# A change to a kernel

A Trainium2 kernel in raw Bass. Each change is traced through the code before it is run; then its result is given, and at the end why.

## The inputs

From the reference program:

~~~python
kernel_name = 'mk_xattn_ffn_d2_seqx_r4_1cfae7'
~~~

The reference program's inputs, by name, type and shape:

~~~text
x: float32 [4, 512, 512]
ctx_1024: float32 [4, 512, 256]
L0_xattn_Wq: float32 [128, 256]
L0_xattn_bq: float32 [128]
L0_xattn_Wk: float32 [128, 256]
L0_xattn_bk: float32 [128]
L0_ffn_w_router: float32 [512]
L0_ffn_wq: float32 [512, 2048]
L0_ffn_bq: float32 [2048]
L0_ffn_wk: float32 [512, 1024]
L0_ffn_bk: float32 [1024]
L0_ffn_wv: float32 [512, 1024]
L0_ffn_bv: float32 [1024]
L0_ffn_wo: float32 [2048, 512]
L0_ffn_w_gate: float32 [512, 2048]
L0_ffn_w_up: float32 [512, 2048]
L0_ffn_w_down: float32 [2048, 512]
L0_ffn_ln1_w: float32 [512]
L0_ffn_ln2_w: float32 [512]
L1_xattn_Wq: float32 [512, 512]
L1_xattn_bq: float32 [512]
L1_xattn_Wk: float32 [256, 512]
L1_xattn_bk: float32 [512]
L1_xattn_Wv: float32 [256, 512]
L1_xattn_bv: float32 [512]
L1_xattn_Wkv_dca: float32 [256, 1024]
L1_xattn_bkv_dca: float32 [1024]
L1_xattn_qn_w: float32 [32]
L1_xattn_qn_b: float32 [32]
L1_xattn_kn_w: float32 [32]
L1_xattn_kn_b: float32 [32]
L1_xattn_kn_dca_w: float32 [32]
L1_xattn_kn_dca_b: float32 [32]
L1_xattn_Wo: float32 [512, 512]
L1_xattn_bo: float32 [512]
L1_ffn_gate_w: float32 [512, 32]
L1_ffn_w_gate: float32 [32, 512, 352]
L1_ffn_w_up: float32 [32, 512, 352]
L1_ffn_w_down: float32 [32, 352, 512]
L1_ffn_sw_gate: float32 [512, 704]
L1_ffn_sw_up: float32 [512, 704]
L1_ffn_sw_down: float32 [704, 512]
~~~

## The kernel

This version passes the check below. Parts that the changes do not touch are left out, as marked.

~~~python
import math
from contextlib import ExitStack
import numpy as np
import concourse.bass as bass
from concourse import mybir
F32 = mybir.dt.float32
F32R = mybir.dt.float32r
I32 = mybir.dt.int32
U32 = mybir.dt.uint32
ALU = mybir.AluOpType
ACT = mybir.ActivationFunctionType
AX = mybir.AxisListType
P = 128
B, S, D = 4, 512, 512
TOK = B * S
NT = TOK // P
JT = S // P
CC = D // P
# ... lines 19 to 22 left out
def sbuf(nc, stack, name, shape, dt=F32):
    return stack.enter_context(nc.sbuf_tensor(name, shape, dt))
def far_sbuf(nc, stack, name, shape, dt=F32):
    return stack.enter_context(nc.sbuf_tensor(name, shape, dt, side="right"))
def sems(nc, c, prefix, names):
    made = [nc.alloc_semaphore(prefix + n) for n in names.split()]
    c.of_stage += made
    return made
# ... lines 31 to 37 left out
    def __init__(self, eng, sem, base=0):
        self.eng, self.sem, self.n, self.base = eng, sem, 0, base
# ... lines 40 to 80 left out
def map_attention(nc, c):
    with ExitStack() as stack:
# ... lines 83 to 121 left out
        def _(dve):
# ... lines 123 to 148 left out
            def add(b, j):
                dve.wait_ge(mixed, b * JT + j + 1)
                row = c.X[:, b * JT + j, :]
# ... lines 152 to 277 left out
def token_choice_ffn(nc, c):
# ... lines 279 to 287 left out
    with ExitStack() as kept:
        slot_hot_T = sbuf(nc, kept, "b_slot_hot_T", [P, NT, P])
        picked = sbuf(nc, kept, "b_picked", [P, GROUPS, D])
# ... lines 291 to 312 left out
        with ExitStack() as stack:
            hs = sbuf(nc, stack, "b_hs", [P, NT, D])
# ... lines 315 to 323 left out
            ones = sbuf(nc, stack, "b_ones", [B, S])
# ... lines 325 to 468 left out
        with ExitStack() as stack:
# ... lines 470 to 484 left out
            scored, max_ready, exp_ready, prob_ready, prob_turned, probT_ready, valued, oT_ready, out_ready, added = sems(
                nc, c, "b_", "scored max_ready exp_ready prob_ready prob_turned probT_ready valued oT_ready out_ready added")
            wo_loaded = [wo_even, wo_odd]
            turn_ready, masked, inverted = sems(nc, c, "b_", "turn_ready masked inverted")
# ... lines 489 to 510 left out
            def _(dve):
# ... lines 512 to 536 left out
                def a_head(h, par, first=False, last_head=False):
# ... lines 538 to 548 left out
                    nc.vector.tensor_tensor(flat, flat, rsum[:].unsqueeze(2).broadcast_to((P, QH * GROUPS, SLOTS)),
                                            ALU.mult).then_inc(prob_ready, 1)
# ... lines 551 to 564 left out
            def _(act):
                rms_act(act)
                with act.Fori(0, KVH) as h:
                    act.wait_ge(qk_turned, h + 1)
                    nc.scalar.copy(qT[:].rearrange("p q s -> p (q s)"), c.bank[2][:])
                    nc.scalar.copy(kT[:], c.bank[3][:, 0:SLOTS]).then_inc(qkT_ready, 1)
# ... lines 571 to 581 left out
                    nc.scalar.copy(oT[:], c.bank[2][:]).then_inc(oT_ready, 1)
            @block.tensor
            def _(pe):
# ... lines 585 to 594 left out
                def out(h, par, loads, first=False):
                    pe.wait_ge(oT_ready, h + 1)
                    pe.wait_ge(wo_loaded[par], loads * 16)
# ... lines 598 to 645 left out
        with ExitStack() as stack:
# ... lines 647 to 652 left out
            gated, upped, silu_ready, mid_ready, mid_turned, midT_ready, out_ready = sems(
                nc, c, "b_", "gated upped silu_ready mid_ready mid_turned midT_ready mlp_ready")
            chain_dve, diff_ready, spread, landed = sems(nc, c, "b_", "chain3 diff_ready spread landed")
            piece_high, piece_low, hT_high_ready, hT_low_ready, midT_low_ready = sems(
# ... lines 657 to 720 left out
            def _(act):
                def high_of(*pieces):
                    for p in pieces:
# ... lines 724 to 727 left out
                        nc.scalar.copy(high[p % RING][:], raw[p % RAW][:]).then_inc(piece_high, 1)
                def silus(n):
                    act.wait_ge(gated, n + 1)
                    for g in range(GROUPS):
                        last = nc.scalar.activation(act_g[:, g, :], c.bank[g][:], ACT.Silu)
                    last.then_inc(silu_ready, 1)
                def copy_midT(n):
                    act.wait_ge(mid_turned, n + 1)
                    for g in range(GROUPS):
                        last = nc.scalar.copy(midT_high[:, g, :], c.bank[4 + g][:])
                    last.then_inc(midT_ready, 1)
# ... lines 739 to 741 left out
                nc.scalar.copy(hT_high[:], hT[:]).then_inc(hT_high_ready, 1)
# ... lines 743 to 816 left out
class Scores:
# ... lines 818 to 822 left out
        self.row = [gu_flat[:, n * 2 * S:(n + 1) * 2 * S].rearrange("p (a j d) -> p a j d", a=2, j=JT) for n in range(2)]
# ... lines 824 to 834 left out
        self.rows_loaded, self.turned, self.high_ready, self.exact_ready, self.low_ready = [made[2 * n:2 * n + 2] for n in range(5)]
# ... lines 836 to 849 left out
    def load_rows(self, sp, g):
        b, hc = g // (X_H * X_HD // P), g % (X_H * X_HD // P)
        for kind, name in enumerate(("d_xq", "d_xk")):
            sp.dma_start(self.row[kind][:, g % 2], self.c.dram[name][b, :, hc * P:(hc + 1) * P].rearrange("(j p) d -> p j d", p=P)).then_inc(
# ... lines 854 to 859 left out
    def split(self, act, g, kind):
# ... lines 861 to 863 left out
        self.nc.scalar.copy(self.high[kind][:, g % 3, :], self.first).then_inc(self.high_ready[kind], 1)
        if g >= 1:
            act.wait_ge(self.low_ready[kind], g)
        self.nc.scalar.copy(self.exact[kind][:], self.first).then_inc(self.exact_ready[kind], 1)
    def low_part(self, pool, g, kind):
        pool.wait_ge(self.exact_ready[kind], g + 1)
        pool.wait_ge(self.high_ready[kind], g + 1)
# ... lines 871 to 897 left out
def project_heads(nc, c):
    H, HD, LAST = X_H, X_HD, X_LAST
    MAIN = S - LAST
    SCALE = HD ** -0.5
    with ExitStack() as stack:
# ... lines 903 to 922 left out
        q_loaded, loaded, kv_loaded, affine_loaded, var_ready, rstd_ready, rows_ready, rows_turned, rowsT_ready, ctx_ready = sems(
            nc, c, "x_", "q_loaded loaded kv_loaded affine_loaded var_ready rstd_ready rows_ready rows_turned rowsT_ready ctx_ready")
        q_weights_ready, kv_weights_ready, q_done, kv_done, q_copied, k_copied, hvar_ready, hrstd_ready, squared, dve_chain = sems(
            nc, c, "x_", "q_weights_ready kv_weights_ready q_done kv_done q_copied k_copied hvar_ready hrstd_ready squared dve_chain")
        q_scaled, k_scaled, zeroed, stored_even, stored_odd, sel_loaded = sems(
# ... lines 928 to 936 left out
        def _(sp):
# ... lines 938 to 961 left out
            for b in range(B):
                for tile, name, ready in ((v[:, b % 2], "d_xv", k_copied), (q[b % 2][:], "d_xq", q_scaled), (k[b % 2][:], "d_xk", k_scaled)):
                    if b == B - 1 and ready is not k_copied:
                        continue
                    sp.wait_ge(ready, (b + 1) * (JT if ready is k_copied else 1))
# ... lines 967 to 995 left out
        def _(dve):
# ... lines 997 to 1004 left out
            def sum_squares(b, a):
                dve.wait_ge(squared, b * 2 + a + 1)
                chain.link(nc.vector.reduce_sum(hrstd[:, a, :], squares[:].rearrange("p j (h d) -> p (j h) d", d=HD), AX.X))
                nc.vector.tensor_scalar(hrstd[:, a, :], hrstd[:, a, :], 1.0 / HD, 1e-6, ALU.mult, ALU.add).then_inc(hvar_ready, 1)
# ... lines 1009 to 1071 left out
        def _(act):
            for b in range(B):
# ... lines 1074 to 1076 left out
                nc.scalar.copy(ctx_last[:, :, P - LAST:P], c.ctxT[:, b, :, MAIN:S]).then_inc(ctx_ready, 1)
# ... lines 1078 to 1144 left out
TOPK = 6
EG = 4
EPG = E_ // EG
M = 352
SLOT_TILES = TOK * TOPK // P + E_
ROUTED_TILES = SLOT_TILES - 1
SHARED_TILES = 2 * NT
# ... lines 1152 to 1157 stand in the diff
def hold_routing(nc, c, stack):
    c.hs = sbuf(nc, stack, "f_hs", [P, NT, ROW])
    c.mv = sbuf(nc, stack, "f_mv", [P, NT, 2])
    c.rstd = sbuf(nc, stack, "f_rstd", [P, NT])
# ... lines 1162 to 1165 left out
    c.earlier = sbuf(nc, stack, "f_earlier", [P, EG, EG])
# ... lines 1167 to 1199 left out
        self.earlier, self.iota = c.earlier, c.iota
# ... lines 1201 to 1246 left out
def context_attention(nc, c):
    H, HD, LAST = X_H, X_HD, X_LAST
# ... lines 1249 to 1255 left out
    with ExitStack() as stack:
# ... lines 1257 to 1266 left out
        ones = sbuf(nc, stack, "y_ones", [P, 2, HD])
# ... lines 1268 to 1275 left out
        const_loaded, w_loaded, zeros_set, zeros_stored, nmax_set, blank_set, v_even, v_odd = sems(
            nc, c, "y_", "const_loaded w_loaded zeros_set zeros_stored nmax_set blank_set v_even v_odd")
        nmax_turned, nmaxT_ready, exp_ready, added_two, added_three = sems(
            nc, c, "y_", "nmax_turned nmaxT_ready exp_ready added_two added_three")
        summed, sums_ready, inverted, scales_ready, main_valued, last_valued, main_scaled, last_scaled = sems(
            nc, c, "y_", "summed sums_ready inverted scales_ready main_valued last_valued main_scaled last_scaled")
        mixed, out_ready, added = sems(nc, c, "y_", "mixed out_ready added")
        stats_ready, var_ready, rstd_ready, rows_ready, rows_turned, rowsT_ready, gated, logitsT_ready, logits_turned, exped = sems(
            nc, c, "y_", "stats_ready var_ready rstd_ready rows_ready rows_turned rowsT_ready gated logitsT_ready logits_turned exped")
        choice_loaded, set_loaded, choice_chain, weighed = sems(nc, c, "y_", "choice_loaded set_loaded choice_chain weighed")
        k_squared, k_var_ready, k_rstd_ready, q_scaled, k_scaled, q_stored, k_stored = sems(
# ... lines 1287 to 1298 left out
        def _(sp):
# ... lines 1300 to 1307 left out
            sp.dma_start(ones[:], c.dram["i_ones"].rearrange("p (a k) -> p a k", a=2)).then_inc(const_loaded, 16)
# ... lines 1309 to 1316 left out
            for g in range(GROUPS):
# ... lines 1318 to 1328 left out
                for n in range(blanks * g // 12, blanks * (g + 1) // 12) if g < 12 else ():
                    sp.dma_start(blank[n], zeros[:].unsqueeze(1).broadcast_to((P, JT, ROW))).then_inc(zeros_stored, 16)
# ... lines 1331 to 1333 left out
                if 4 <= g < 12:
                    sp.dma_start(blank_y[LEAST + g - 4], zeros[:, 0:D].unsqueeze(1).broadcast_to((P, JT, D))).then_inc(zeros_stored, 16)
# ... lines 1336 to 1338 left out
            sp.dma_start(c.gu_in[:, :, 0:M], c.dram["L1_ffn_sw_gate"][:, 0:M].rearrange("(k p) n -> p k n", p=P)).then_inc(set_loaded, 16)
            sp.dma_start(c.gu_in[:, :, M:2 * M], c.dram["L1_ffn_sw_up"][:, 0:M].rearrange("(k p) n -> p k n", p=P)).then_inc(set_loaded, 16)
            sp.wait_ge(inverted, GROUPS)
            sp.dma_start(c.d_in[:, 0:2, :], c.dram["L1_ffn_sw_down"][0:2 * P, :].rearrange("(k p) n -> p k n", p=P)).then_inc(set_loaded, 16)
            sp.dma_start(c.d_in[0:M - 2 * P, 2, :], c.dram["L1_ffn_sw_down"][2 * P:M, :]).then_inc(set_loaded, 16)
# ... lines 1344 to 1391 left out
        def _(dve):
# ... lines 1393 to 1409 left out
            def scale_values(g, a):
                dve.wait_ge((main_valued, last_valued)[a], g + 1)
                nc.vector.tensor_tensor(scale[a][:], SECOND, scale[a][:], ALU.mult).then_inc((main_scaled, last_scaled)[a], 1)
# ... lines 1413 to 1425 left out
            def norm_row(t):
# ... lines 1427 to 1435 left out
                nc.vector.tensor_scalar(c.hs[:, t, 0:D], c.X[:, t, :], c.mv[:, t, 0:1], c.rstd[:, t:t + 1],
                                        ALU.subtract, ALU.mult).then_inc(rows_ready, 1)
            for g in range(GROUPS):
# ... lines 1439 to 1450 left out
                if g == 0:
# ... lines 1452 to 1454 left out
                    nc.vector.tensor_scalar(of, of, 1.0 / HD, 1e-6, ALU.mult, ALU.add).then_inc(k_var_ready, 1)
# ... lines 1456 to 1494 left out
            first.weigh().then_inc(weighed, 1)
# ... lines 1496 to 1500 left out
        def _(act):
            def copy_nmaxT(g):
                act.wait_ge(nmax_turned, g + 1)
                nc.scalar.copy(nmaxT[:], FIRST).then_inc(nmaxT_ready, 1)
# ... lines 1505 to 1525 left out
            def copy_rowsT(b):
# ... lines 1527 to 1531 left out
                for k in range(CC):
                    act.wait_ge(rows_turned, b * CC + k + 1)
                    nc.scalar.copy(rowsT[HELD[b]][k], c.bank[k]).then_inc(rowsT_ready, 1)
            def turn_of(n, of):
                act.wait_ge(gated, n + 1)
                nc.scalar.copy(c.logitsT[of, :], LOGITS_T[of, :]).then_inc(logitsT_ready, 1)
# ... lines 1538 to 1716 left out
def routed_ffn(nc, c):
    ME = 3
    cuts = [0, P, 2 * P, M]
    LAST_M = M - 2 * P
    HALF = NT // 2
    SECOND_SPLIT = 8
    with ExitStack() as stack:
        hs, gu_in, d_in, iota, part, steps_of = c.hs, c.gu_in, c.d_in, c.iota, c.part, c.steps_of
        hot, member, members_before = c.hot, c.member, c.members_before
        slots = sbuf(nc, stack, "f_slots", [P, TOPK, NT], U32)
        tile_set = sbuf(nc, stack, "f_tile_set", [1, P], I32)
        tiles_through = sbuf(nc, stack, "f_tiles_through", [1, E_ + TOPK], I32)
# ... lines 1729 to 1736 stand in the diff
        rowT_low = [sbuf(nc, stack, f"e_rowT_low{n}", [P, CC, P], F32R) for n in range(2)]
        silu = [sbuf(nc, stack, f"e_silu{n}", [P, M]) for n in range(2)]
        mid = [sbuf(nc, stack, f"e_mid{n}", [P, M]) for n in range(2)]
        midT_high = sbuf(nc, stack, "e_midT_high", [P, ME, P], F32R)
        midT_low = sbuf(nc, stack, "e_midT_low", [P, ME, P], F32R)
        spare = c.logitsT
        tri, expert_diag, tile_expert = spare[:, 0:P], spare[:, P:2 * P], spare[:, 2 * P:3 * P]
        slotsf = spare[:, 3 * P:3 * P + TOPK * NT].rearrange("p (k t) -> p k t", k=TOPK)
        place, work = [c.rowsT[:, n, :].rearrange("p (t e) -> p t e", t=NT) for n in range(2)]
# ... lines 1746 to 1750 left out
        through = sbuf(nc, stack, "r_through", [P, E_])
        first_slot = sbuf(nc, stack, "r_first_slot", [P, E_])
        expert_of = sbuf(nc, stack, "r_expert_of", [P, 1])
        small = sbuf(nc, stack, "r_small", [P, E_])
        members_ready, counted, expert_ready, expert_turned, dve_chain, slots_ready, table_ready, ones_set, tri_loaded = sems(
            nc, c, "r_", "members_ready counted expert_ready expert_turned dve_chain slots_ready table_ready ones_set tri_loaded")
# ... lines 1757 to 1765 stand in the diff
            nc, c, "e_", "row_turned blocks_turned rowT_high_ready rowT_low_ready gate_done up_done silu_ready mid_ready mid_turned")
        midT_high_ready, midT_low_ready, down_done, y_copied = sems(
            nc, c, "e_", "midT_high_ready midT_low_ready down_done y_copied")
        sorted_tiles = c.dram["d_sorted"].rearrange("(t p) d -> p t d", p=P)
        sorted_blocks = c.dram["d_sorted"].rearrange("(t n b) d -> b t n d", n=P // BLOCK, b=BLOCK)
# ... lines 1771 to 1784 stand in the diff
            def load(n, order, gate, up, down):
                sp.wait_ge(gate_split, n)
                sp.dma_start(gu_in[:, :, 0:M], gate.rearrange(order, p=P)).then_inc(gate_loaded, 16)
                sp.wait_ge(up_split, n)
                sp.dma_start(gu_in[:, :, M:2 * M], up.rearrange(order, p=P)).then_inc(up_loaded, 16)
                sp.wait_ge(down_split, n)
                sp.dma_start(d_in[:, 0:2, :], down[0:2 * P, :].rearrange("(k p) n -> p k n", p=P)).then_inc(down_loaded, 16)
                sp.dma_start(d_in[0:LAST_M, 2, :], down[2 * P:M, :]).then_inc(down_loaded, 16)
            def shared(n):
                half = slice(n * M, (n + 1) * M)
                load(n, "(k p) n -> p k n", c.dram["L1_ffn_sw_gate"][:, half], c.dram["L1_ffn_sw_up"][:, half], c.dram["L1_ffn_sw_down"][half, :])
            def expert(e):
                load(e + 2, "(p k) n -> p k n", *(c.dram[w][bass.ds(e, 1)].rearrange("a k n -> (a k) n")
                              for w in ("L1_ffn_w_gate", "L1_ffn_w_up", "L1_ffn_w_down")))
            sp.dma_start(tri[:], c.dram["i_tri"]).then_inc(tri_loaded, 16)
            shared(1)
            for e in range(2):
# ... lines 1802 to 1809 stand in the diff
                sp.wait_ge(gathered[t % GATHERS], 16 * ((NT * (TOPK - 1) + t) // GATHERS + 1))
                sp.dma_start(c.out.rearrange("b (j p) d -> p (b j) d", p=P)[:, t, :], c.X[:, t, :]).then_inc(x_stored, 16)
            sp.wait_ge(x_stored, 16 * NT)
        @block.gpsimd
        def _(pool):
            def arrived(sem, n):
# ... lines 1816 to 1823 stand in the diff
                                        d_high[0:LAST_M, par, 2, :].bitcast(F32), ALU.subtract).then_inc(down_split, 1)
            def split(n, par, place, done=None):
# ... lines 1826 to 1834 stand in the diff
                pool.wait_ge(high_ready, 3 * place + 2)
                nc.gpsimd.tensor_tensor(gu_low[:, par, :, M:2 * M], gu_in[:, :, M:2 * M],
                                        gu_high[:, par, :, M:2 * M].bitcast(F32), ALU.subtract).then_inc(up_split, 1)
                if done is not None:
                    pool.wait_ge(down_done, done)
                arrived(down_loaded, 32 * n)
                split_down(par, 3 * place + 3)
            nc.gpsimd.memset(ones[:], 1.0).then_inc(ones_set, 1)
            pool.wait_ge(ones_set, 1)
            pool.wait_ge(weights_ready, 1)
            for k in range(TOPK):
                pool.wait_ge(slots_ready, k + 1)
                for t in range(NT):
# ... lines 1848 to 1850 left out
                    nc.gpsimd.indirect_dma_start(c.dram["d_sorted"], bass.IndirectOffsetOnAxis(ap=slots[:, k, t:t + 1], axis=0),
                                                 hs[:, t, :], None).then_inc(scattered[n % SCATTERS], 16)
# ... lines 1853 to 1856 left out
            def gather(numbers):
                for n in numbers:
# ... lines 1859 to 1863 left out
                    nc.gpsimd.indirect_dma_start(c.X[:, t, :], None, c.dram["d_y"],
                                                 bass.IndirectOffsetOnAxis(ap=slots[:, k, t:t + 1], axis=0),
                                                 compute_op=ALU.add).then_inc(gathered[n % GATHERS], 16)
                return n
            with pool.Fori(2, E_ // 2 - 1) as n:
                for par in range(2):
                    done = pool.value_load(tiles_through[0:1, bass.ds(n * 2 + (par - 4), 1)], min_val=1, max_val=TILES)
# ... lines 1871 to 1876 left out
            gather(range(BETWEEN * 3, NT * TOPK))
        def pieces(par):
            return ((gate_loaded, gate_split, 16, [(gu_in[:, :, 0:M], gu_high[:, par, :, 0:M], gu_low[:, par, :, 0:M])]),
                    (up_loaded, up_split, 16, [(gu_in[:, :, M:2 * M], gu_high[:, par, :, M:2 * M], gu_low[:, par, :, M:2 * M])]),
                    (down_loaded, down_split, 32, [(d_in[:, 0:2, :], d_high[:, par, 0:2, :], d_low[:, par, 0:2, :]),
# ... lines 1882 to 1891 stand in the diff
            def copy_rowT(i, par):
                act.wait_ge(row_turned, i + 1)
                nc.scalar.copy(rowT_high[par][:], XT.rearrange("p (k n) -> p k n", k=CC)).then_inc(rowT_high_ready, 1)
            def copy_blocks(i, par):
                act.wait_ge(blocks_turned, i - SHARED_TILES + 1)
                act.wait_ge(up_done, i - 1)
                nc.scalar.copy(rowT_high[par][:].rearrange("p k (n b) -> p k n b", b=BLOCK),
                               XT.rearrange("p (n k b) -> p k n b", k=CC, b=BLOCK)).then_inc(rowT_high_ready, 1)
            def copy_midT(i):
                act.wait_ge(mid_turned, i + 1)
                nc.scalar.copy(midT_high[:, 0:2, :], HT[:, 0:2 * P].rearrange("p (k n) -> p k n", k=2))
                nc.scalar.copy(midT_high[0:LAST_M, 2, :], HT[0:LAST_M, 2 * P:3 * P]).then_inc(midT_high_ready, 1)
# ... lines 1904 to 1919 stand in the diff
                arrived, _, amount, parts = pieces(n % 2)[p]
                if n > 0:
                    act.wait_ge(arrived, amount * n)
                for whole, high, _ in parts:
                    last = nc.scalar.copy(high, whole)
                last.then_inc(set_high, 1)
            high_part(0, 0)
            copy_rowT(0, 0)
# ... lines 1928 to 1934 stand in the diff
            act.wait_ge(down_done, NT)
# ... lines 1936 to 1951 stand in the diff
        @block.vector
        def _(dve):
            chain = Chain(dve, dve_chain)
            link = chain.link
            def low_rowT(i, par):
# ... lines 1957 to 1976 stand in the diff
                nc.vector.tensor_tensor(midT_low[:, 0:2, :], HT[:, 0:2 * P].rearrange("p (k n) -> p k n", k=2),
                                        midT_high[:, 0:2, :].bitcast(F32), ALU.subtract)
                nc.vector.tensor_tensor(midT_low[0:LAST_M, 2, :], HT[0:LAST_M, 2 * P:3 * P],
                                        midT_high[0:LAST_M, 2, :].bitcast(F32), ALU.subtract).then_inc(midT_low_ready, 1)
            def multiply(i, par, taken=None):
                dve.wait_ge(silu_ready, i + 1)
                dve.wait_ge(up_done, i + 1)
                if taken is None:
                    nc.vector.tensor_tensor(mid[par][:], silu[par][:], U[par][:, 0:M], ALU.mult).then_inc(mid_ready, 1)
                else:
                    dve.wait_ge(weight_taken, taken)
                    nc.vector.scalar_tensor_tensor(mid[par][:], silu[par][:], row_weight[par][:], U[par][:, 0:M],
                                                   ALU.mult, ALU.mult).then_inc(mid_ready, 1)
            def copy_y(i, par, stored=None):
                dve.wait_ge(down_done, i + 1)
                if stored is not None:
                    dve.wait_ge(y_stored[par], stored)
                nc.vector.tensor_copy(y[par][:], Y[par]).then_inc(y_copied, 1)
# ... lines 1995 to 2000 left out
            def low_part(n, p):
                dve.wait_ge(set_high, 3 * n + p + 1)
# ... lines 2003 to 2006 left out
            def shared_steps(i):
                if i > 0:
                    low_midT(i - 1)
                if i + 1 < SHARED_TILES:
                    low_rowT(i + 1, (i + 1) % 2)
# ... lines 2012 to 2025 stand in the diff
                link(nc.vector.memset(members_before[:, 0, :], 0.0))
                for t in range(1, NT):
                    link(nc.vector.tensor_tensor(members_before[:, t, :], members_before[:, t - 1, :], member[:, t - 1, :], ALU.add))
                nc.vector.tensor_tensor(small[:], members_before[:, NT - 1, :], member[:, NT - 1, :], ALU.add).then_inc(members_ready, 1)
            def lay_out_tiles():
                dve.wait_ge(counted, 1)
                nc.vector.tensor_copy(place[:].rearrange("p t e -> p (t e)"), PLACES)
                nc.vector.tensor_copy(count[:], TOTALS).then_inc(counts_taken, 1)
                dve.wait_ge(counts_taken, 1)
                for h in range(2):
                    of = slice(h * E_ // 2, (h + 1) * E_ // 2)
                    shape = (P, E_ // 2, NT)
                    both = over.rearrange("p (e n) -> p e n", n=NT)
                    link(nc.vector.tensor_tensor(both, count[:, of].unsqueeze(2).broadcast_to(shape),
                                                 steps_of[:].unsqueeze(1).broadcast_to(shape), ALU.is_gt))
# ... lines 2041 to 2047 left out
                nc.vector.tensor_scalar(expert_diag[:], c.ident[:], expert_of[:], None, ALU.mult).then_inc(expert_ready, 1)
# ... lines 2049 to 2100 left out
            for p in range(3):
                low_part(2, p)
            dve.wait_ge(choice_ready, 1)
            for i in range(NT + 2, SHARED_TILES):
# ... lines 2105 to 2123 stand in the diff
            for i in (TILES - 1, TILES - 2):
                dve.wait_ge(y_stored[i % 2], 16 * ((i - SHARED_TILES) // 2 + 1))
                dve.nop().then_inc(y_copied, 1)
        @block.tensor
        def _(pe):
            def count_members():
                pe.wait_ge(members_ready, 1)
                flat, before = member.rearrange("p t e -> p (t e)"), members_before.rearrange("p t e -> p (t e)")
                pe.wait_ge(y_copied, COUNTED - 1)
                nc.tensor.matmul(PLACES, tri[:], flat, start=True, stop=False)
                nc.tensor.matmul(PLACES, ones[:], before, start=False, stop=True)
                pe.wait_ge(y_copied, COUNTED)
                nc.tensor.matmul(TOTALS, ones[:], small[:], start=True, stop=True).then_inc(counted, 1)
            def turn_experts():
                pe.wait_ge(expert_ready, 1)
                pe.wait_ge(y_copied, PLACED - 1)
                nc.tensor.matmul(EXPERTS, ones[:], expert_diag[:], start=True, stop=True).then_inc(expert_turned, 1)
            def turn_row(i):
                for k in range(CC):
                    last = nc.tensor.transpose(XT[:, k * P:(k + 1) * P], hs[:, i % NT, k * P:(k + 1) * P], c.ident[:])
                last.then_inc(row_turned, 1)
# ... lines 2145 to 2162 left out
            def down(i, par, e, before=None):
# ... lines 2164 to 2166 left out
                if before is not None:
                    pe.wait_ge(y_copied, before)
                for k in range(ME):
                    n = cuts[k + 1] - cuts[k]
                    for m, w in enumerate((d_high, d_low)):
                        nc.tensor.matmul(Y[par].unsqueeze(1), midT_high[0:n, k, :], w[0:n, bass.ds(buffer, 1), k, :],
                                         start=(k == 0 and m == 0), stop=False)
                pe.wait_ge(midT_low_ready, i + 1)
                for k in range(ME):
                    n = cuts[k + 1] - cuts[k]
                    last = nc.tensor.matmul(Y[par].unsqueeze(1), midT_low[0:n, k, :], d_high[0:n, bass.ds(buffer, 1), k, :],
                                            start=False, stop=(k == ME - 1))
                last.then_inc(down_done, 1)
            def set_of(i):
                return pe.value_load(tile_set[0:1, bass.ds(i - SHARED_TILES, 1)], min_val=2, max_val=E_ + 1)
            def tile(i, par, e, old, turns=False, used=None, before=None, also=None):
                pe.wait_ge(rowT_high_ready, i + 1)
                pe.wait_ge(gate_split, e + 1)
                if used is not None:
                    pe.wait_ge(mid_ready, used)
                buffer = e % 2
                product(G[par], par, buffer, 0, i + 1).then_inc(gate_done, 1)
                if old is not None:
                    turn_mid(i - 1, 1 - par)
                if turns:
                    turn_row(i + 1)
                pe.wait_ge(up_split, e + 1)
                product(U[par], par, buffer, M).then_inc(up_done, 1)
                if also is not None:
                    pe.wait_ge(also, 1)
                if old is not None:
                    down(i - 1, 1 - par, old, before)
            def shared_tile(i, also=None):
                tile(i, i % 2, i // NT, (i - 1) // NT if i > 0 else None, turns=(i + 1 < SHARED_TILES),
                     used=(i - 1 if i >= 2 else None), before=(i - 2 if i >= 3 else None), also=also)
# ... lines 2202 to 2206 left out
            pe.wait_ge(ones_set, 1)
            count_members()
            for i in range(COUNTED + 1, PLACED + 1):
                shared_tile(i, also=counts_taken)
            turn_experts()
            for i in range(PLACED + 1, SHARED_TILES):
                shared_tile(i, also=table_ready)
            tile(SHARED_TILES, 0, set_of(SHARED_TILES), 1, used=SHARED_TILES - 1, before=SHARED_TILES - 2)
            tile(SHARED_TILES + 1, 1, set_of(SHARED_TILES + 1), set_of(SHARED_TILES), used=SHARED_TILES, before=SHARED_TILES - 1)
            with pe.Fori(SHARED_TILES // 2 + 1, LOOP_END) as n:
                tile(n * 2, 0, set_of(n * 2), set_of(n * 2 - 1), used=n * 2 - 1, before=n * 2 - 2)
                tile(n * 2 + 1, 1, set_of(n * 2 + 1), set_of(n * 2), used=n * 2, before=n * 2 - 1)
            for i in range(LOOP_END * 2, TILES):
                tile(i, i % 2, set_of(i), set_of(i - 1), used=i - 1, before=i - 2)
            turn_mid(TILES - 1, (TILES - 1) % 2)
            down(TILES - 1, (TILES - 1) % 2, set_of(TILES - 1), TILES - 2)
def build(nc, aps, out):
    c = Core()
    c.dram = aps
    c.out = out
    c.of_stage = []
    with ExitStack() as stack:
# ... lines 2229 to 2232 left out
        c.psum = stack.enter_context(nc.psum_tensor("psum", [P, 8, 512], F32))
        c.bank = [c.psum[:, n, :] for n in range(8)]
        half_set, = sems(nc, c, "g_", "half_set")
# ... lines 2236 to 2281 left out
def kernel(**inputs):
# ... lines 2283 to 2292 left out
    aps["d_sorted"] = nc.dram_tensor("d_sorted", (SLOT_TILES * P, ROW), F32).ap()
# ... lines 2294 to 2298 left out
~~~

## The check

Each version is built for the chip and then run in the instruction-level simulator with its race detector on. The run must end, and the outputs must be finite and agree with the reference within bounds. A version can fail by a data race, a semaphore race, a deadlock, NaN or inf, wrong values, a read of memory that it has not written, or a refusal by the build. The simulator fills memory that was never written with NaN and refuses most reads of bytes that still belong to an earlier tile.

## Change 1, to the kernel above

~~~diff
--- before.py
+++ after.py
@@ -1152,6 +1152,7 @@
 TILES = SHARED_TILES + ROUTED_TILES
 ROW = D + 2 * TOPK
 BLOCK = 32
+ROWS = 4
 SCATTERS = 2
 GATHERS = 4
 BETWEEN = 3
@@ -1729,8 +1730,8 @@
         ones = sbuf(nc, stack, "e_ones", [P, P])
         gu_high, gu_low = [sbuf(nc, stack, f"e_gu_{part}", [P, 2, CC, 2 * M], F32R) for part in ("high", "low")]
         d_high, d_low = [sbuf(nc, stack, f"e_d_{part}", [P, 2, ME, D], F32R) for part in ("high", "low")]
-        row = [sbuf(nc, stack, f"e_row{n}", [P, D]) for n in range(2)]
-        side = [sbuf(nc, stack, f"e_side{n}", [P, 2 * TOPK]) for n in range(2)]
+        row = [hs[:, n, 0:D] for n in range(ROWS)]
+        side = [hs[:, n, D:ROW] for n in range(ROWS)]
         picked = [sbuf(nc, stack, f"e_picked{n}", [P, TOPK]) for n in range(2)]
         row_weight = [sbuf(nc, stack, f"e_row_weight{n}", [P, 1]) for n in range(2)]
         rowT_high = [sbuf(nc, stack, f"e_rowT_high{n}", [P, CC, P], F32R) for n in range(2)]
@@ -1757,9 +1758,10 @@
         weights_ready, counts_taken, choice_ready = sems(nc, c, "r_", "weights_ready counts_taken choice_ready")
         scattered = sems(nc, c, "e_", " ".join(f"scattered{n}" for n in range(SCATTERS)))
         gathered = sems(nc, c, "e_", " ".join(f"gathered{n}" for n in range(GATHERS)))
-        row_even, row_odd, y_even, y_odd, weight_taken, x_stored, set_high = sems(
-            nc, c, "e_", "row_even row_odd y_even y_odd weight_taken x_stored set_high")
-        row_loaded, y_stored = [row_even, row_odd], [y_even, y_odd]
+        row_loaded = sems(nc, c, "e_", " ".join(f"row_loaded{n}" for n in range(ROWS)))
+        y_even, y_odd, asked_copied, weight_taken, x_stored, set_high = sems(
+            nc, c, "e_", "y_even y_odd asked_copied weight_taken x_stored set_high")
+        y_stored = [y_even, y_odd]
         gate_loaded, up_loaded, down_loaded, arrivals_seen, high_ready, gate_split, up_split, down_split = sems(
             nc, c, "e_", "gate_loaded up_loaded down_loaded arrivals_seen high_ready gate_split up_split down_split")
         row_turned, blocks_turned, rowT_high_ready, rowT_low_ready, gate_done, up_done, silu_ready, mid_ready, mid_turned = sems(
@@ -1771,14 +1773,16 @@
         y_tiles = c.dram["d_y"].rearrange("(t p) d -> p t d", p=P)
         block = stack.enter_context(nc.Block())
         G, U, XT, HT, Y = [c.bank[0], c.bank[1]], [c.bank[2], c.bank[3]], c.bank[4], c.bank[5], [c.bank[6], c.bank[7]]
+        ASKED = [HT[:, ME * P + n * TOPK:ME * P + (n + 1) * TOPK] for n in range(2)]
         COUNTED, PLACED = 2, 4
         PLACES, TOTALS, EXPERTS = Y[COUNTED % 2], Y[1 - COUNTED % 2][:, 0:E_], Y[PLACED % 2][:, 0:P]
         LOOP_END = (TILES - 3) // 2
-        def load_row(eng, tile, par):
+        QUAD_END = (TILES - 1 - ROWS) // ROWS
+        def load_row(eng, tile, place):
             for r in range(P // BLOCK):
-                eng.dma_start(row[par][r * BLOCK:(r + 1) * BLOCK, :].rearrange("b (n q) -> b n q", n=P // BLOCK).unsqueeze(1),
-                              sorted_blocks[:, tile, :, r * P:(r + 1) * P]).then_inc(row_loaded[par], 16)
-            eng.dma_start(side[par][:].unsqueeze(1), sorted_tiles[:, tile, D:ROW]).then_inc(row_loaded[par], 16)
+                eng.dma_start(row[place][r * BLOCK:(r + 1) * BLOCK, :].rearrange("b (n q) -> b n q", n=P // BLOCK).unsqueeze(1),
+                              sorted_blocks[:, tile, :, r * P:(r + 1) * P]).then_inc(row_loaded[place], 16)
+            eng.dma_start(side[place].unsqueeze(1), sorted_tiles[:, tile, D:ROW]).then_inc(row_loaded[place], 16)
         LANDED = 16 * (P // BLOCK + 1)
         @block.sync
         def _(sp):
@@ -1802,8 +1806,9 @@
                 expert(e)
             for landed in scattered:
                 sp.wait_ge(landed, NT * TOPK // SCATTERS * 16)
-            for par in range(2):
-                load_row(sp, slice(par, par + 1), par)
+            sp.wait_ge(row_turned, NT + ROWS)
+            for n in range(ROWS):
+                load_row(sp, slice(n, n + 1), n)
             with sp.Fori(2, E_) as e:
                 expert(e)
             for t in range(NT):
@@ -1816,8 +1821,8 @@
                 pool.wait_ge(sem, n)
                 pool.nop().then_inc(arrivals_seen, 1)
             def split_down(par, highs):
-                nc.gpsimd.tensor_tensor(d_high[:, par, 0:2, :], d_in[:, 0:2, :], ones[:, 0:1].unsqueeze(2).broadcast_to((P, 2, D)), ALU.mult)
-                nc.gpsimd.tensor_tensor(d_high[0:LAST_M, par, 2, :], d_in[0:LAST_M, 2, :], ones[0:LAST_M, 0:1].broadcast_to((LAST_M, D)), ALU.mult).then_inc(high_ready, 1)
+                nc.gpsimd.tensor_copy(d_high[:, par, 0:2, :], d_in[:, 0:2, :])
+                nc.gpsimd.tensor_copy(d_high[0:LAST_M, par, 2, :], d_in[0:LAST_M, 2, :]).then_inc(high_ready, 1)
                 pool.wait_ge(high_ready, highs)
                 nc.gpsimd.tensor_tensor(d_low[:, par, 0:2, :], d_in[:, 0:2, :], d_high[:, par, 0:2, :].bitcast(F32), ALU.subtract)
                 nc.gpsimd.tensor_tensor(d_low[0:LAST_M, par, 2, :], d_in[0:LAST_M, 2, :],
@@ -1826,9 +1831,9 @@
                 if done is not None:
                     pool.wait_ge(up_done, done)
                 arrived(gate_loaded, 16 * n)
-                nc.gpsimd.tensor_tensor(gu_high[:, par, :, 0:M], gu_in[:, :, 0:M], ones[:, 0:1].unsqueeze(2).broadcast_to((P, CC, M)), ALU.mult).then_inc(high_ready, 1)
+                nc.gpsimd.tensor_copy(gu_high[:, par, :, 0:M], gu_in[:, :, 0:M]).then_inc(high_ready, 1)
                 arrived(up_loaded, 16 * n)
-                nc.gpsimd.tensor_tensor(gu_high[:, par, :, M:2 * M], gu_in[:, :, M:2 * M], ones[:, 0:1].unsqueeze(2).broadcast_to((P, CC, M)), ALU.mult).then_inc(high_ready, 1)
+                nc.gpsimd.tensor_copy(gu_high[:, par, :, M:2 * M], gu_in[:, :, M:2 * M]).then_inc(high_ready, 1)
                 pool.wait_ge(high_ready, 3 * place + 1)
                 nc.gpsimd.tensor_tensor(gu_low[:, par, :, 0:M], gu_in[:, :, 0:M], gu_high[:, par, :, 0:M].bitcast(F32),
                                         ALU.subtract).then_inc(gate_split, 1)
@@ -1882,10 +1887,15 @@
                                                    (d_in[0:LAST_M, 2, :], d_high[0:LAST_M, par, 2, :], d_low[0:LAST_M, par, 2, :])]))
         @block.scalar
         def _(act):
-            def load(i, par):
+            def load(i, place):
                 act.wait_ge(weight_taken, i - SHARED_TILES + 1)
                 act.wait_ge(blocks_turned, i - SHARED_TILES + 1)
-                load_row(act, bass.ds(i + 2 - SHARED_TILES, 1), par)
+                load_row(act, bass.ds(i + ROWS - SHARED_TILES, 1), place)
+            def copy_asked(i, par, place, loads, taken=None):
+                act.wait_ge(row_loaded[place], LANDED * loads)
+                if taken is not None:
+                    act.wait_ge(weight_taken, taken)
+                nc.scalar.copy(ASKED[par], side[place][:, TOPK:2 * TOPK]).then_inc(asked_copied, 1)
             def silus(i, par):
                 act.wait_ge(gate_done, i + 1)
                 nc.scalar.activation(silu[par][:], G[par][:, 0:M], ACT.Silu).then_inc(silu_ready, 1)
@@ -1904,16 +1914,21 @@
             def store(i, par):
                 act.wait_ge(y_copied, i + 1)
                 act.dma_start(y_tiles[:, bass.ds(i - SHARED_TILES, 1), :], y[par][:].unsqueeze(1)).then_inc(y_stored[par], 16)
-            def steps(i, par, loads=False, stores=False, old=True, more=True, blocks=True):
-                if loads:
-                    load(i, par)
-                if more and blocks:
-                    copy_blocks(i + 1, 1 - par)
+            def steps(i, par, old=True, more=True):
                 silus(i, par)
                 if old:
                     copy_midT(i - 1)
-                if more and not blocks:
+                if more:
                     copy_rowT(i + 1, 1 - par)
+            def routed_steps(i, place, fills, loads=True, stores=True, more=True):
+                par = place % 2
+                if more:
+                    copy_blocks(i + 1, 1 - par)
+                    copy_asked(i + 1, 1 - par, (place + 1) % ROWS, fills, i - SHARED_TILES if stores else None)
+                silus(i, par)
+                copy_midT(i - 1)
+                if loads:
+                    load(i, place)
                 if stores:
                     store(i - 2, par)
             def high_part(n, p):
@@ -1928,7 +1943,7 @@
             high_part(0, 1)
             high_part(0, 2)
             for i in range(NT + 2):
-                steps(i, i % 2, old=(i > 0), blocks=False)
+                steps(i, i % 2, old=(i > 0))
                 if SECOND_SPLIT <= i < SECOND_SPLIT + 3:
                     high_part(1, i - SECOND_SPLIT)
             act.wait_ge(up_done, NT)
@@ -1936,16 +1951,17 @@
             for p in range(3):
                 high_part(2, p)
             for i in range(NT + 2, SHARED_TILES - 1):
-                steps(i, i % 2, blocks=False)
+                steps(i, i % 2)
             steps(SHARED_TILES - 1, 1, more=False)
             copy_blocks(SHARED_TILES, 0)
-            for i in range(SHARED_TILES, SHARED_TILES + 2):
-                steps(i, i % 2, loads=True)
-            with act.Fori(SHARED_TILES // 2 + 1, LOOP_END) as n:
-                for par in range(2):
-                    steps(n * 2 + par, par, loads=True, stores=True)
-            for i in range(LOOP_END * 2, TILES):
-                steps(i, i % 2, loads=(i + 2 < TILES), stores=True, more=(i + 1 < TILES))
+            copy_asked(SHARED_TILES, 0, 0, 1)
+            for i in range(SHARED_TILES, SHARED_TILES + ROWS):
+                routed_steps(i, i % ROWS, (i + 1 - SHARED_TILES) // ROWS + 1, stores=(i >= SHARED_TILES + 2))
+            with act.Fori(SHARED_TILES // ROWS + 1, QUAD_END) as n:
+                for q in range(ROWS):
+                    routed_steps(n * ROWS + q, q, n + ((q + 1) // ROWS + 1 - SHARED_TILES // ROWS))
+            for i in range(QUAD_END * ROWS, TILES):
+                routed_steps(i, i % ROWS, (i + 1 - SHARED_TILES) // ROWS + 1, loads=(i + ROWS < TILES), more=(i + 1 < TILES))
             copy_midT(TILES - 1)
             for i in range(TILES - 2, TILES):
                 store(i, i % 2)
@@ -1957,20 +1973,21 @@
                 dve.wait_ge(rowT_high_ready, i + 1)
                 nc.vector.tensor_tensor(rowT_low[par][:], XT.rearrange("p (k n) -> p k n", k=CC),
                                         rowT_high[par][:].bitcast(F32), ALU.subtract).then_inc(rowT_low_ready, 1)
-            def turn_blocks(i, par, loads):
+            def turn_blocks(i, place, loads):
                 dve.wait_ge(rowT_low_ready, i)
-                dve.wait_ge(row_loaded[par], LANDED * loads)
+                dve.wait_ge(row_loaded[place], LANDED * loads)
                 nc.vector.transpose(XT.rearrange("p (n k b) -> p n k b", k=CC, b=BLOCK),
-                                    row[par][:].rearrange("p (n b k) -> p n k b", k=CC, b=BLOCK)).then_inc(blocks_turned, 1)
+                                    row[place].rearrange("p (n b k) -> p n k b", k=CC, b=BLOCK)).then_inc(blocks_turned, 1)
             def low_blocks(i, par):
                 dve.wait_ge(rowT_high_ready, i + 1)
                 nc.vector.tensor_tensor(rowT_low[par][:].rearrange("p k (n b) -> p k n b", b=BLOCK),
                                         XT.rearrange("p (n k b) -> p k n b", k=CC, b=BLOCK),
                                         rowT_high[par][:].bitcast(F32).rearrange("p k (n b) -> p k n b", b=BLOCK),
                                         ALU.subtract).then_inc(rowT_low_ready, 1)
-            def take_weight(i, par):
+            def take_weight(i, par, place):
                 expert = tile_expert[:, bass.ds(i - SHARED_TILES, 1)]
-                nc.vector.scalar_tensor_tensor(picked[par][:], side[par][:, TOPK:2 * TOPK], expert, side[par][:, 0:TOPK],
+                dve.wait_ge(asked_copied, i - SHARED_TILES + 1)
+                nc.vector.scalar_tensor_tensor(picked[par][:], ASKED[par], expert, side[place][:, 0:TOPK],
                                                ALU.is_equal, ALU.mult, accum_out=row_weight[par][:]).then_inc(weight_taken, 1)
             def low_midT(i):
                 dve.wait_ge(midT_high_ready, i + 1)
@@ -2012,14 +2029,14 @@
                 multiply(i, i % 2)
                 if i > 0:
                     add_y(i - 1, (i - 1) % 2)
-            def routed_steps(i, par, more=True, loads=None):
+            def routed_steps(i, place, fills, more=True):
+                par = place % 2
+                if more:
+                    turn_blocks(i + 1, (place + 1) % ROWS, fills)
+                    low_blocks(i + 1, 1 - par)
+                    take_weight(i + 1, 1 - par, (place + 1) % ROWS)
                 low_midT(i - 1)
-                if more:
-                    low_blocks(i + 1, 1 - par)
-                    take_weight(i + 1, 1 - par)
                 multiply(i, par, i - SHARED_TILES + 1)
-                if loads is not None:
-                    turn_blocks(i + 2, par, loads)
             wide = (P, NT, E_)
             last_batch = Choice(nc, chain, c, NT - JT, NT)
             def add_before():
@@ -2105,19 +2122,18 @@
                 shared_steps(i)
             turn_blocks(SHARED_TILES, 0, 1)
             low_blocks(SHARED_TILES, 0)
-            take_weight(SHARED_TILES, 0)
-            turn_blocks(SHARED_TILES + 1, 1, 1)
-            routed_steps(SHARED_TILES, 0, loads=2)
+            take_weight(SHARED_TILES, 0, 0)
+            routed_steps(SHARED_TILES, 0, 1)
             add_y(SHARED_TILES - 1, 1)
-            for i in range(SHARED_TILES + 1, SHARED_TILES + 4):
-                routed_steps(i, i % 2, loads=(i - SHARED_TILES) // 2 + 2)
+            for i in range(SHARED_TILES + 1, SHARED_TILES + ROWS):
+                routed_steps(i, i % ROWS, (i + 1 - SHARED_TILES) // ROWS + 1)
                 copy_y(i - 1, (i - 1) % 2, 16 if i == SHARED_TILES + 3 else None)
-            with dve.Fori(SHARED_TILES // 2 + 2, LOOP_END) as n:
-                for par in range(2):
-                    routed_steps(n * 2 + par, par, loads=n - SHARED_TILES // 2 + 2)
-                    copy_y(n * 2 + par - 1, 1 - par, 16 * (n - SHARED_TILES // 2 - 1 + par))
-            for i in range(LOOP_END * 2, TILES):
-                routed_steps(i, i % 2, more=(i + 1 < TILES), loads=((i - SHARED_TILES) // 2 + 2 if i + 2 < TILES else None))
+            with dve.Fori(SHARED_TILES // ROWS + 1, QUAD_END) as n:
+                for q in range(ROWS):
+                    routed_steps(n * ROWS + q, q, n + ((q + 1) // ROWS + 1 - SHARED_TILES // ROWS))
+                    copy_y(n * ROWS + q - 1, 1 - q % 2, 16 * (n * 2 + (q - 1) // 2 - SHARED_TILES // 2))
+            for i in range(QUAD_END * ROWS, TILES):
+                routed_steps(i, i % ROWS, (i + 1 - SHARED_TILES) // ROWS + 1, more=(i + 1 < TILES))
                 copy_y(i - 1, (i - 1) % 2, 16 * ((i - 1 - SHARED_TILES) // 2))
             low_midT(TILES - 1)
             copy_y(TILES - 1, (TILES - 1) % 2, 16 * ((TILES - 1 - SHARED_TILES) // 2))
~~~

### Trace

1. Diff in order.
- `ROWS = 4` added.
- `row`/`side` become views of `hs[:, 0..3]`.
- Four `row_loaded` semaphores and `asked_copied` are created.
- `ASKED` is HT (bank 5) columns 384:390 and 390:396. `QUAD_END` is added. `load_row` takes a place.
- SP waits `row_turned` for `NT + ROWS` and fills four places.
- Pool makes the high parts with `tensor_copy`.
- ACT gets `load(i, place)`, `copy_asked` and `routed_steps`. The loop goes by fours.
- DVE: `turn_blocks`, `take_weight`, `routed_steps` and its loop change. `take_weight` reads ASKED.

2. Trip counts. SHARED_TILES is 32. PLACES is a full 512-column bank written from `member` as (t e) with 16 t, which suggests E_ = 32. Then TILES = 32 + 127 = 159 and QUAD_END = 154 // 4 = 38. ACT peels tiles 32..35, loops n = 9..37 (tiles 36..151), then runs 152..158. Loads happen at i = 32..154 and fetch routed tiles 4..126, the last one needed. The coverage is complete.

3. Do the fill counts match? Tile j uses place j % 4 and fill (j-32)//4 + 1. In the loop `n + ((q + 1) // ROWS + 1 - 8)`: n = 9, q = 0 gives tile 37, fill 2; q = 3 gives tile 40, fill 3. Tile 158 gives 32. LANDED is 16*5 = 80, five DMAs per fill. These agree.

4. May a refill overwrite a place still being read? `load(i, place)` waits `weight_taken` and `blocks_turned` for i-31, so both DVE readers of tile i are done. The ACT reader, `copy_asked(i)`, precedes `take_weight(i)` through `dve.wait_ge(asked_copied, i - SHARED_TILES + 1)`. The previous fill had fully landed before those readers ran, so the increments of two fills do not mix either.

5. Is `hs` free when SP fills it? Scatter reads end at the `scattered` waits. PE reads `hs[:, i % NT, ...]` in `turn_row`; tiles 16..19 are the second and last use of places 0..3. The count `row_turned >= 20` covers them. What those turns need of SP, shared sets 0 and 1 and `tri` among it, is loaded earlier in SP order, so no cycle arises there.

6. y_stored counts in the DVE loop: i = 36 gives 18 + (-1) - 16 = 1, so 16 for `copy_y(35)`, matching (35-32)//2 = 1. i = 39 gives 18 + 1 - 16 = 3, matching (38-32)//2. Correct.

7. Pool `tensor_copy` is SBUF to SBUF from F32 to F32R, legal in memory terms; Pool's subtractions still wait `high_ready`, and PE's reads wait for `gate_split`, `up_split` and `down_split`, which those subtractions raise. Whether this copy rounds as the multiply did, the Trainium skill does not say.

8. ACT writes ASKED in fp32, a 4-byte PSUM write, and DVE then has one PSUM tensor input. Legal. Bytes 384..395 do not meet the transposes' 0..383. Does the bank stay exclusive, though? The Trainium skill, on the PSUM page, says that two different engines on one bank and quadrant at once raise a collision even at disjoint columns, and that the guard must be by bank.

9. Ordering of `copy_asked(i+1)`, in ACT step i. Before it ACT has waited `blocks_turned` for i+1, `up_done >= i` (`act.wait_ge(up_done, i - 1)` with argument i+1), `row_loaded`, and `weight_taken >= i - 32`. For i = 40: `up_done >= 40` means U of tile 39 is finished, so PE has passed turn_mid(38). It says nothing of turn_mid(39), which PE issues in tile(40) after G of tile 40.

10. Can turn_mid(39) run by then? It consumes mid of tile 39, from DVE `multiply(39)` in step 39. DVE's `turn_blocks(41)` opens step 40, after that multiply. So when ACT sees `blocks_turned` for 41, mid 39 has been issued earlier on DVE. G of tile 40 needs `rowT_high_ready >= 41` and the low part of tile 40, both made in step 39. Its other waits likewise concern earlier work. PE may thus be in G(40), in turn_mid(39), or past it.

11. Does another edge separate them? ACT waits `mid_turned >= 40` only in `copy_midT(39)`, placed after `copy_asked(41)` and `silus(40)`. `asked_copied` is waited for only by DVE; no PE line has it, and the body of turn_mid, left out and untouched, cannot name this new semaphore. Existing signals ACT gives before `copy_asked(41)`, such as `rowT_high_ready`, do not cover the copy. `silu_ready` for 41 comes after it, but mid of tile 39 needs only `silu_ready` 40. Nothing printed orders ACT's write of bank 5 with PE's transposes into bank 5.

12. The DVE reader has the same gap: `take_weight(41)` reads ASKED once `asked_copied` comes and precedes `low_midT(39)`, whose wait on `midT_high_ready` is what would prove turn_mid(39) finished. PE may write HT during that read. Against DVE itself ACT is safe: low_midT(38) precedes turn_blocks(41), and low_midT(39) follows take_weight(41).

13. First occurrence: `copy_asked(32)` follows copy_midT(30), while turn_mid(31) sits in tile(32), released by `copy_blocks(32)` and the low part rather than by the copy. The same pair is already open there, and it repeats for every routed tile.

14. Deadlock? Step i of DVE waits for ACT's copies of step i, which wait `up_done >= i` from tile(i-1) and `weight_taken` of tile i-1. U(i-1) needs rows made a step earlier. The chain descends, so no cycle is seen.

15. Weighing: ring indices, counts and refills hold. The fault forecast is a PSUM bank conflict on bank 5 between ACT's `copy_asked` (or DVE's `take_weight`) and PE's turn of mid, unordered in every routed tile. Pool rounding is a lesser doubt, met only in values.

Verdict before the run: it fails with a data race (chance of passing: 13 in 100).

### Result

The version failed with a data race.

~~~text
PsumBankConflict: PSUM bank conflict (core 0): PE WRITE(psum) and the earlier Activation WRITE(psum) both use PSUM bank 5, partitions 0-31, and nothing orders them: the earlier instruction is Activation instruction #600 and engine PE is only synchronized with Activation instructions through #599.
Prior Instruction I-8820 : ACT TensorCopy wait:S[e_row_loaded0]>=80 out=[dt.float32@psum_set+2944:[[4096, 128], [1, 6]]] in=[dt.float32@f_hs_set+518:[[8384, 128], [1, 6]]]  update:S[e_asked_copied]++1
Current Instruction I-11767 :  PE Matmult wait:S[e_mid_ready]>=32 out=[dt.float32@psum_set+2560:[[4096, 128], [1, 128]]] in=[dt.float32@ident_set:[[128, 128], [1, 128]], dt.float32@e_mid1_set:[[352, 128], [1, 128]]] start_tensor_calc=True stop_tensor_calc=True is_transpose=True tile_size=(128, 128) tile_position=(0, 0) 
~~~

## Trying a fix

Steps 11 and 13 found this fault: Activation #600 is `copy_asked(32)`, reading place 0 at `f_hs_set+518`; PE's `mid_ready>=32` transpose is `turn_mid(31)`. Each copy needs the preceding `mid_turned`; tile 32's `take_weight` follows `multiply(31)`, so its copy needs `mid_turned` 32 explicitly.

~~~diff
--- before.py
+++ after.py
@@ -1925,7 +1925,8 @@
                 if more:
                     copy_blocks(i + 1, 1 - par)
-                    copy_asked(i + 1, 1 - par, (place + 1) % ROWS, fills, i - SHARED_TILES if stores else None)
                 silus(i, par)
                 copy_midT(i - 1)
+                if more:
+                    copy_asked(i + 1, 1 - par, (place + 1) % ROWS, fills, i - SHARED_TILES if stores else None)
                 if loads:
                     load(i, place)
@@ -1955,4 +1956,5 @@
             steps(SHARED_TILES - 1, 1, more=False)
             copy_blocks(SHARED_TILES, 0)
+            act.wait_ge(mid_turned, SHARED_TILES)
             copy_asked(SHARED_TILES, 0, 0, 1)
             for i in range(SHARED_TILES, SHARED_TILES + ROWS):
~~~

After `copy_midT(i - 1)`, turn i-1 is finished; turn i needs `multiply(i)`, which follows `take_weight(i + 1)`, so both ASKED accesses sit between turns. `copy_blocks` 33 keeps `copy_midT(31)` behind `take_weight(32)`. The new wait for turn 31 needs only `copy_blocks(32)` and `low_blocks(32)`, both earlier, so no cycle appears. Pool's copy rounding and the reuse of `hs` remain risks that the first fault may have hidden. Chance of passing: 83 in 100.

The patched version passed the check.

The run confirms the reordered copy and the wait together, not each hunk alone; the patched version was not run on a chip. It cures the fault and keeps the change. "needs only `copy_blocks(32)` and `low_blocks(32)`" is false: tile 32 also waits for `gate_split`, and turn 31 for `mid_ready>=32`. The patch also rests on `turn_mid`, whose body is left out, raising `mid_turned` only when its last transpose is done. For tile 32 alone, PE could instead wait for `weight_taken` 1 before turn 31; that was not run.

## Why change 1 failed

The PSUM page gives the rule: two engines on one bank and quadrant need an order, disjoint columns included. Before the change `take_weight` read both operands from SBUF, and bank 5's readers followed `mid_turned` or `midT_high_ready`. A chip would be harmed when accesses overlap: PSUM_COLLISION, status 1004 and mostly dropped ScalarE writes, at disjoint columns on one host. How often this kernel would hit it was not run.

The trace in hindsight. The forecast was right. Steps 11 and 13 decided it. Step 12 is false where it calls ACT safe against DVE: ACT's `copy_midT(39)` reads bank 5 after `copy_asked(41)` and waits only for `mid_turned`, so it is unordered with DVE's `take_weight(41)` reading ASKED in the same bank, and the PSUM page counts two reads by different engines as a collision. Step 8 says bytes 384..395 where the numbers are fp32 columns; its conclusion stands.

Step 2 inferred `E_` = 32 from the full PLACES bank, since its definition is not printed; the finding does not need it. Step 11 also reasoned about the unprinted body of `turn_mid`, and the message bears it out.

The patched version keeps the ring, its counts, the SP wait of step 5 and Pool's `tensor_copy`, so the doubt of step 7 is settled for the simulator only. Step 12's gap between `take_weight` and PE is closed, since the read now falls between two turns. The pair that step 12 missed is closed too: `copy_midT(39)` now precedes `copy_asked(41)`, for which `take_weight(41)` waits. For tile 32, `copy_midT(31)` follows `copy_blocks(33)`, whose `blocks_turned` wait comes after `take_weight(32)` on DVE.

To carry over. When a change parks a small operand in spare columns of a PSUM bank, list every other engine that uses that bank in the same quadrants and find a wait ordering each with both the new write and the new read. A semaphore that only the consumer waits for does not by itself hold back the bank's other writer.
